# Relative-position attention block, then a Fourier-filter block, each with an MLP

A Trainium2 kernel in raw Bass, and a series of changes to it. Each change is traced through the code, then its result is given.

Each of the five engines runs its own program, and semaphores alone order them. For each of 12 heads the tensor engine walks 54 key steps: `scores` fills banks 3 to 6, the scalar engine takes the exponential, and `values` accumulates in bank 7. Between these steps, ring units in banks 0 to 2 compute the row maxima of coming query groups and transpose finished outputs, and the vector engine drains them. SP refills the two-slot buffers `ka`, `qc`, `kc` and `qv` from DRAM and carries the negated maxima through `m_d`. Later phases run projection and MLPs in chunks of four token tiles, and the Fourier filter in those chunks and in groups of five frequencies.

## The inputs

The reference program's inputs, by name, type and shape:

~~~text
x: float32 [1, 48, 48, 192]
L0_conv_qkv_w: float32 [192, 576]
L0_conv_qkv_b: float32 [576]
L0_conv_proj_w: float32 [192, 192]
L0_conv_proj_b: float32 [192]
L0_conv_rel_pos_h: float32 [95, 16]
L0_conv_rel_pos_w: float32 [95, 16]
L0_conv_ln1_g: float32 [192]
L0_conv_ln1_b: float32 [192]
L0_conv_ln2_g: float32 [192]
L0_conv_ln2_b: float32 [192]
L0_conv_mlp_w1: float32 [192, 768]
L0_conv_mlp_b1: float32 [768]
L0_conv_mlp_w2: float32 [768, 192]
L0_conv_mlp_b2: float32 [192]
L1_conv_g1: float32 [192]
L1_conv_be1: float32 [192]
L1_conv_g2: float32 [192]
L1_conv_be2: float32 [192]
L1_conv_w1: float32 [8, 24, 24, 2]
L1_conv_b1: float32 [8, 24, 2]
L1_conv_w2: float32 [8, 24, 24, 2]
L1_conv_b2: float32 [8, 24, 2]
L1_conv_fc1_w: float32 [192, 768]
L1_conv_fc1_b: float32 [768]
L1_conv_fc2_w: float32 [768, 192]
L1_conv_fc2_b: float32 [192]
~~~

## The kernel

This version passes the check below. Parts that the changes do not touch are left out, as marked.

~~~python
from contextlib import ExitStack
import concourse.bass as bass
from concourse import mybir
F32 = mybir.dt.float32
F16 = mybir.dt.float16
ALU = mybir.AluOpType
ACT = mybir.ActivationFunctionType
AX = mybir.AxisListType.X
ds = bass.ds
S = 48
N = S * S
C = 192
C2 = C // 2
NH = 12
HD = C // NH
SCALE = HD ** -0.5
T = 96
NT = N // T
CT = 4
NC = NT // CT
CW = CT * T
HID = 4 * C
HM = HID // 128
KT = N // 128
QW = 2 * CW
NQ = N // QW
STEPS = NQ * KT
GS = STEPS // NQ
MP = 5
MW = 464
GT = KT // NQ
GU = GT * MP
LEAD = 15
H3 = 3
OR = 6
OT = S // OR
KF = S // 2 + 1
NB = 8
BS = C // NB
R3 = S // 3
NV = 9
QR = 3 * HD + 4 * R3
LAM = 0.01
KG = 5
G = KF // KG
EPS = 1e-5
WS = 256.0
def chunks(eng, body):
    body(0, True)
    body(1, True)
    with eng.Fori(2, NC - 1) as c:
        body(c, True)
    body(NC - 1, False)
def wait_used(eng, sem, count):
    if not (isinstance(count, int) and count <= 0):
        eng.wait_ge(sem, count)
def norm_chunk(dve, nc, src, stats, mv, rstd, dst, sem, n, dst_free, beside_root=lambda: None):
    dve.nop(nofuse=True)
    for t in range(CT):
# ... lines 60 to 66 left out
    dve.wait_ge(sem["mean"], n + 1)
    nc.vector.tensor_scalar(rstd[:, 0, :], mv[:, :, 1], EPS, None, ALU.add).then_inc(sem["var"], 1)
    beside_root()
    dve.wait_ge(sem["rstd"], n + 1)
# ... lines 71 to 75 left out
def norm_root(pool, nc, rstd, sem, n):
    pool.wait_ge(sem["var"], n + 1)
    nc.gpsimd.tensor_tensor(rstd[:, 1, :], rstd[:, 0, :], rstd[:, 2, :], ALU.pow).then_inc(sem["rstd"], 1)
def build(nc, d, out):
    ctx = ExitStack()
    with ctx:
        def sb(name, shape, dt=F32, where=ctx):
            return where.enter_context(nc.sbuf_tensor(name, shape, dt))
        def sem(name):
            return ctx.enter_context(nc.semaphore(name))
        def norm_sems(name):
            return {k: sem(f"{name}_{k}") for k in ("stats", "mean", "var", "rstd", "out")}
        kq_d = nc.dram_tensor("kq_d", (2, 2, C, N), F16).ap()
        qw_d = nc.dram_tensor("qw_d", (2, C, N), F16).ap()
        rel_d = nc.dram_tensor("rel_d", (2, NH, S, 2, N), F16).ap()
        m_d = nc.dram_tensor("m_d", (2, QW), F16).ap()
        u1_d = nc.dram_tensor("u1_d", (S, 2, KF, C), F32).ap()
        u2_d = nc.dram_tensor("u2_d", (S, 2, KF, C), F32).ap()
# ... lines 94 to 169 left out
        ps = ctx.enter_context(nc.psum_tensor("ps", [128, 8, 512], F32))
# ... lines 171 to 266 left out
        NCONST = [0]
        FIRST = 16 * 5
        def load(eng, dst, src):
            eng.dma_start(dst, src, allow_slow_non_contiguous=True).then_inc(consts, 16)
            NCONST[0] += 16
        def load_weights(eng):
            load(eng, w_proj[:, :, :], d["L0_conv_proj_w"].rearrange("(k p) n -> p k n", p=C2))
            for i, bu in enumerate(("L0_conv_mlp_b1", "L1_conv_fc1_b")):
                load(eng, b_up[i][:, :], d[bu].rearrange("(m p) -> p m", p=128))
            load(eng, gain[1][:, :], d["L0_conv_ln2_g"].rearrange("(k p) -> p k", p=C2))
            load(eng, shift[1][:, :], d["L0_conv_ln2_b"].rearrange("(k p) -> p k", p=C2))
            load(eng, gain[2][:, :], d["L1_conv_g2"].rearrange("(k p) -> p k", p=C2))
            load(eng, shift[2][:, :], d["L1_conv_be2"].rearrange("(k p) -> p k", p=C2))
            for i, nm in enumerate(("L0_conv_proj_b", "L0_conv_mlp_b2", "L1_conv_g1", "L1_conv_be1", "L1_conv_fc2_b")):
                load(eng, rows[:, i, :], d[nm].rearrange("(o c) -> o c", o=1).to_broadcast([T, C]))
        def load_transforms(eng):
            load(eng, dft_w[:, :], d["c_dft_w"])
            load(eng, idft_w[:, :], d["c_idft_w"])
            load(eng, dft_h[:, :, :], d["c_dft_h"])
            load(eng, f_b1[:, :, :].rearrange("p r k -> p (r k)"), d["f_b1"].rearrange("r (k p) -> p (r k)", p=C2))
            for r in range(2):
                load(eng, f_b2[r * S:(r + 1) * S, :], d["f_b2"][r:r + 1, :].to_broadcast([S, C]))
        def load_filters(eng, layer):
            eng.wait_ge(fw_zero, 1)
            for b in range(NB):
                p0 = (b % 4) * BS
                load(eng, f_w[p0:p0 + BS, layer, b // 4, :, p0:p0 + BS],
                     d["f_w"][layer, :, b].rearrange("r k o -> k r o"))
        def wait_consts(eng):
            eng.wait_ge(consts, ALL_CONSTS)
        ALL_CONSTS = 16 * (1 + 4 + 2 + 5 + 3 + 1 + 2 + 2 * NB)
        assert GU * 6 == 2 * GS * 5
        GROUP_K = LEAD % 5 + 5
        STORES = (16 * 4, 16 * 2)
        def units(first, last):
            at = {x: [] for x in range(2 * STEPS)}
            for x in range(2 * STEPS):
# ... lines 304 to 313 left out
        def chunk_of(x, c):
            return x[:, ds(c, 1), :, :, :].rearrange("p o k l t -> p (o k) l t")
        def is_at(n, head):
            return isinstance(n, int) and n == head
        def units_of(n):
            return units(is_at(n, 0), is_at(n, NH - 1))
        def flat(n):
            return [u for x in range(2 * STEPS) for u in units_of(n)[x]]
        before = [("max", 0, k) for k in range(GU)] + [("max", 1, k) for k in range(LEAD)]
        before.insert(GU + GROUP_K, ("mt", 0, 0))
        U_HEAD = len(flat(1))
        U_ALL = len(before) + len(flat(0)) + (NH - 2) * U_HEAD + len(flat(NH - 1)) + 1
        PAIRS = STEPS // 2
        def units_before(n):
            return len(before) + (0 if is_at(n, 0) else n * U_HEAD - 1)
        def units_to(n, kind, group):
            return units_before(n) + [u[:2] for u in flat(n)].index((kind, group)) + 1
        FREE_BANK = 2
        M_STEP = 13
        def ring_slot(n, p, u):
            if is_at(n, NH - 1) and flat(n)[u][:2] == ("out", 1):
                return FREE_BANK
            return (len(before) + (0 if is_at(n, 0) else p * U_HEAD - 1) + u) % RING
        def s4(p, s):
            return (p * STEPS + s) % 4
        RING = 3
        assert U_HEAD % RING == 0 and MW * (MP - 1) < N <= MW * MP <= 512 * MP
        POOL_TILES = 4
        AT_SLOT, PROJECT_SLOT, NORM_SLOT = 64, 72, 92
# ... lines 343 to 351 left out
        def _(sp):
            def load_x(c):
                wait_used(sp, ln1["out"], c - 1)
                sp.dma_start(xin2[c % 2][:, :, :], x_t[:, c * CT:(c + 1) * CT, :]).then_inc(x_in[c % 2], 16)
            def load_q96(k, c2):
                cols = slice(2 * c2 * CW, 2 * (c2 + 1) * CW)
                for r, part in enumerate((0, 1, 0)):
                    src = (kq_d[1, part], qw_d[part])[k][:, cols].rearrange("(x m) t -> m x t", m=2 * HD)
                    dst = q96[k][2 * HD * r:2 * HD * (r + 1), :, :, cols].rearrange("p g i t -> p (g i) t")
                    sp.dma_start(dst, src).then_inc(qw_in if k else qh_in[c2], 16)
            def load_q_rows(c2):
                for c in (2 * c2, 2 * c2 + 1):
                    sp.wait_ge(kq_out[c % 2], 64 * (c // 2 + 1))
                load_q96(0, c2)
            def load_q_columns(c2):
                for c in (2 * c2, 2 * c2 + 1):
                    sp.wait_ge(kqw_out[c % 2], 32 * (c // 2 + 1))
                load_q96(1, c2)
            def first(dst, src):
                sp.dma_start(dst, src, allow_slow_non_contiguous=True).then_inc(first_in, 16)
            load_x(0)
            first(w_qkv[0:C2, :, :], d["L0_conv_qkv_w"].rearrange("(k p) n -> p k n", p=C2))
# ... lines 374 to 379 left out
            for c in range(NC):
# ... lines 381 to 383 left out
                for i in range(4):
                    dst = kq_d[i // 2, :, (i % 2) * C2:(i % 2 + 1) * C2, c * CW:(c + 1) * CW]
                    sp.dma_start(dst.rearrange("l p t -> p l t"), khl[:, c % 2, i, :, :]).then_inc(kq_out[c % 2], 16)
                if c in (2, 4):
                    load_q_rows(c // 2 - 1)
                sp.wait_ge(qw_ok, c * 2 + 2)
                for i in range(2):
                    dst = qw_d[:, i * C2:(i + 1) * C2, c * CW:(c + 1) * CW]
                    sp.dma_start(dst.rearrange("l p t -> p l t"), khlw[:, c % 2, i, :, :]).then_inc(kqw_out[c % 2], 16)
                if c in (2, 4):
                    load_q_columns(c // 2 - 1)
            load_q_rows(NC // 2 - 1)
            load_q_columns(NC // 2 - 1)
            sp.dma_start(sel[:, :, :], d["c_sel"]).then_inc(sel_in, 16)
            def load_c(n, p, step=None):
                parts = [(qc[0:HD, p, :], kq_d[1, 0:1, ds(n * HD, HD), :]),
                         (kc[0:HD, p, :], kq_d[0, 0:1, ds(n * HD, HD), :])]
                for ab in range(2):
                    parts.append((qc[HD + ab * S:HD + (ab + 1) * S, p, :], rel_d[ab, ds(n, 1), :, 0, :]))
                for i, (dst, src) in enumerate(parts):
                    if step is not None:
                        sp.wait_ge(s_ps, step + i)
                    sp.dma_start(dst, src.rearrange("o p t -> (o p) t")).then_inc(c_in[p], 16)
            def load_k(n, p, step=None):
                for r, part in enumerate((0, 0, 1)):
                    if step is not None:
                        sp.wait_ge(s_ps, step + r)
                    sp.dma_start(ka[r * HD:(r + 1) * HD, p, :],
                                 kq_d[0, part:part + 1, ds(n * HD, HD), :].rearrange("o p t -> (o p) t"))\
                      .then_inc(k_in[p], 16)
            def load_qv(n, q, b, step=None):
                def rows(ab, i):
                    return rel_d[ab, ds(n, 1), i * R3:(i + 1) * R3, :, q * QW:(q + 1) * QW]\
                        .rearrange("o r h t -> (r h) o t").to_broadcast([2 * R3, 3, QW])
                v3 = qv[:, b, :, :].rearrange("p (i j) t -> p i j t", j=3)
                parts = [(qv[r * HD:(r + 1) * HD, b, :, :],
                          kq_d[1, part:part + 1, ds(n * HD, HD), q * QW:(q + 1) * QW]
                          .rearrange("o p t -> p o t").to_broadcast([HD, NV, QW]))
                         for r, part in enumerate((0, 1, 0))]
                for i in range(3):
                    r = 3 * HD
                    parts.append((v3[r:r + 2 * R3, i, :, :], rows(0, i)))
                    r += 2 * R3
                    parts.append((v3[r:r + 2 * R3, :, i, :], rows(1, i)))
                for i, (dst, src) in enumerate(parts):
                    if step is not None:
                        wait_used(sp, s_ps, step + i)
                    sp.dma_start(dst, src).then_inc(qv_in[b], 16)
            def m_through_dram(n, p, q, count):
                b = (p + q) % 2
                sp.wait_ge(unit_ok, count)
                sp.dma_start(m_d[b].rearrange("(k t) -> k t", t=128), mneg[:, :]).then_inc(m_out, 16)
                sp.wait_ge(m_out, 16 * (n * NQ + q + 1))
                sp.dma_start(qv[QR:QR + 1, b, :, :],
                             m_d[b:b + 1, :].unsqueeze(1).to_broadcast([1, NV, QW])).then_inc(qv_in[b], 16)
            def period(n, p):
                last = is_at(n, NH - 1)
                for q in range(1, NQ):
                    step = n * STEPS + (q - 1) * GS
                    load_qv(n, q, (p + q) % 2, step)
                    m_through_dram(n, p, q, units_to(n, "mt", q))
                    if q == 1 and not last:
                        load_k(n + 1, 1 - p, step + M_STEP)
                    if q == 2 and not last and not is_at(n, NH - 2):
                        load_c(n + 2, p, step + M_STEP)
                    if is_at(n, 0) and q == 1:
                        load_weights(sp)
                    if is_at(n, 0) and q == 2:
                        load_transforms(sp)
                    if is_at(n, 1):
                        load_filters(sp, q - 1)
                if last:
                    return
                load_qv(n + 1, 0, 1 - p, n * STEPS + (NQ - 1) * GS)
                m_through_dram(n + 1, 1 - p, 0, units_to(n, "mt", NQ))
            def store_rel(s, cols):
                heads = rel_d[s % 2, 2 * H3 * (s // 2):2 * H3 * (s // 2 + 1)]
                for hl in range(2):
                    sp.dma_start(heads[:, :, hl, cols].rearrange("(i e) r t -> (e r) i t", e=2),
                                 stage[s % 2][hl][:, :, cols]).then_inc(q_out[s % 2], 16)
            for s in range(4):
                if s == 3:
                    sp.wait_ge(q_out[0], 2 * STORES[0])
                    for p in range(2):
                        sp.dma_start(kc[HD:HD + 2 * S, p, :], d["c_onehot_c"]).then_inc(onehot_in[1], 16)
                    sp.wait_ge(q_out[1], STORES[1])
                    load_c(0, 0)
                if s % 2 == 0:
                    for half in range(2):
                        sp.wait_ge(op_lo, s * OT + (half + 1) * OT // 2)
                        store_rel(s, slice(half * N // 2, (half + 1) * N // 2))
                else:
# ... lines 476 to 478 left out
            for p in range(2):
# ... lines 480 to 484 left out
                sp.dma_start(ka[QR:QR + 1, p, :], d["c_onehot"][4 * R3:4 * R3 + 1, :]).then_inc(onehot_in[0], 16)
            load_k(0, 0)
            load_qv(0, 0, 0)
            m_through_dram(0, 0, 0, before.index(("mt", 0, 0)) + 1)
            load_c(1, 1)
            for i, (up, dn) in enumerate((("L0_conv_mlp_w1", "L0_conv_mlp_w2"), ("L1_conv_fc1_w", "L1_conv_fc2_w"))):
                sp.dma_start(w_up_f[i][:, :, :], d[up].rearrange("(k p) n -> p k n", p=C2)).then_inc(w_mlp_in, 16)
                sp.dma_start(w_dn_f[i][:, :, :], d[dn].rearrange("(k p) n -> p k n", p=128)).then_inc(w_mlp_in, 16)
            def two_periods(i):
                period(2 * i, 0)
                period(2 * i + 1, 1)
            for i in range(NH // 2 - 1):
                two_periods(i)
            period(NH - 2, 0)
            period(NH - 1, 1)
            def load_xr(c):
                wait_used(sp, xb_ok, c)
                sp.dma_start(xin[:, :, :], x_t[:, ds(c * CT, CT), :]).then_inc(xr_in, 16)
            u1_t = u1_d.rearrange("(t a) r k c -> (a r k) t c", a=2)
            u2_t = u2_d.rearrange("(t a) r k c -> (a r k) t c", a=2)
            def store_u1(c):
                sp.wait_ge(u_ok, c + 1)
                sp.dma_start(u1_t[:, ds(c * CT, CT), :], u_sb[:, :, :]).then_inc(u_out, 16)
# ... lines 508 to 516 left out
            def f_load(g):
                for r in range(2):
                    sp.dma_start(f_in[r * S:(r + 1) * S, g % 2, :, :],
                                 u1_d[:, r, ds(g * KG, KG), :]).then_inc(f_in_ok[g % 2], 16)
# ... lines 521 to 533 left out
            def load_u2(c):
                wait_used(sp, iw_ps, c)
                sp.dma_start(u_sb[:, :, :], u2_t[:, ds(c * CT, CT), :]).then_inc(u2_in, 16)
            def store_out(c):
                sp.wait_ge(up1["sum"], c + 1)
                sp.dma_start(out_t[:, ds(c * CT, CT), :], y_sb[:, :, :]).then_inc(y_out, 16)
# ... lines 540 to 549 left out
        def _(pool):
# ... lines 551 to 581 left out
            def copy_v(n, p):
                nc.gpsimd.tensor_copy(v_ext[:, p, :, 0:HD],
                                      v_all[:, ds(n, 1), :, :].rearrange("p o j c -> p (o j) c")).then_inc(v_in, 1)
# ... lines 585 to 587 left out
            for w in w_up_f + w_dn_f:
                nc.gpsimd.tensor_scalar(w[:, :, :], w[:, :, :], WS, None, ALU.mult).then_inc(w_scaled, 1)
            pool.wait_ge(w_scaled, 4)
            for i in range(2):
                for f, hi in ((w_up_f[i], w_up[i][:, :, 0, :]), (w_dn_f[i], w_dn[i][:, 0, :, :])):
                    nc.gpsimd.tensor_copy(hi, f[:, :, :]).then_inc(w_hi, 1)
            pool.wait_ge(w_hi, 4)
            for i in range(2):
                for f, hi, lo in ((w_up_f[i], w_up[i][:, :, 0, :], w_up[i][:, :, 1, :]),
                                  (w_dn_f[i], w_dn[i][:, 0, :, :], w_dn[i][:, 1, :, :])):
                    nc.gpsimd.tensor_tensor(lo, f[:, :, :], hi, ALU.subtract).then_inc(w_pair, 1)
            for i in range(1, NH // 2):
                for p in range(2):
                    pool.wait_ge(pv_ps, (2 * i + p - 1) * PAIRS)
                    copy_v(2 * i + p, p)
            wait_consts(pool)
            def lo_of_hidden(c, sems, tiles=range(HM)):
                for m in tiles:
                    pool.wait_ge(sems["hi"], c * HM + m + 1)
                    nc.gpsimd.tensor_tensor(hid[:, m, 1, :], hid_f[:, m, :], hid[:, m, 0, :],
                                            ALU.subtract).then_inc(sems["lo"], 1)
            def residual(c):
# ... lines 610 to 629 left out
            def skip(c):
                pool.wait_ge(h1_ok, c + 1)
                nc.gpsimd.tensor_tensor(r3[:, ds(c * CT, CT), :], h1[:, :, :], y_sb[:, :, :],
                                        ALU.add).then_inc(r3_ok, 1)
# ... lines 634 to 647 left out
        def _(act):
# ... lines 649 to 659 left out
            def in_key_order(x):
                return x.rearrange("p (j a b) -> p a j b", j=3, b=R3)
# ... lines 662 to 672 left out
            def table_hi(i):
                act.wait_ge(rel_in, 240)
                nc.scalar.activation(rel_hi[i][:, :, :], rel[i][:, :, :], ACT.Copy).then_inc(rel_h16, 1)
# ... lines 676 to 703 left out
            def attn_chunk(c):
                wait_used(act, at_ps, c)
                nc.scalar.activation(at_c[:, :, :], attn[:, ds(c * CT, CT), :], ACT.Copy).then_inc(at_ok, 1)
            def attn_transposed(c, bank=4):
                act.wait_ge(at_ps, c + 1)
                wait_used(act, pr_ps, c)
                nc.scalar.activation(at_t[:, :, :], ps[0:C2, bank:bank + 2, 0:CW], ACT.Copy).then_inc(att_ok, 1)
            def norm_transposed(c, i, ps_sem, done, bank=4):
                act.wait_ge(ps_sem, c + 1)
                wait_used(act, x_lo, c + i * NC)
                for k in range(2):
                    nc.scalar.activation(xnt_f[:, k, :], ps[0:C2, bank + k, 0:CW], ACT.Identity,
                                         bias=shift[1 + i][:, k:k + 1], scale=gain[1 + i][:, k:k + 1])\
                      .then_inc(done, 1)
                act.wait_ge(done, 2 * c + 2)
                nc.scalar.activation(chunk_of(xnt_all, c)[:, :, 0, :], xnt_f[:, :, :], ACT.Copy).then_inc(x_hi, 1)
            def period(n, p):
                for s in range(STEPS):
                    act.wait_ge(s_ps, n * STEPS + s + 1)
                    if not (is_at(n, 0) and s < 4):
                        act.wait_ge(pv_ps, n * PAIRS + (s - 4) // 2 + 1)
                    nc.scalar.activation(prob[:, s4(p, s), :].rearrange("p (a b) -> p a b", a=2),
                                         ps[:, 3 + 2 * (s % 2):5 + 2 * (s % 2), 0:CW],
                                         ACT.Exp).then_inc(p_ok, 1)
                    if s == 1 and not is_at(n, 0):
                        out_group(n - 1, 1 - p, NQ - 1)
                    elif s % GS == 1 and s > 1:
                        out_group(n, p, s // GS - 1)
                    if is_at(n, NH - 1):
                        if s == AT_SLOT // 2 - 3:
                            act.wait_ge(unit_ok, units_to(n, "out", 0))
                            attn_chunk(0)
                        if s == AT_SLOT // 2 + 1:
                            attn_transposed(0, 0)
                        if s == NORM_SLOT // 2 + 1:
                            norm_transposed(0, 0, t2_ps, xn2_ok, 0)
            def out_group(n, p, q):
                par = (NQ * p + q) % 2
                act.wait_ge(pv_ps, n * PAIRS + (q + 1) * (GS // 2))
                if q == 2:
                    act.wait_ge(unit_ps, units_to(n, "out", 0))
                elif q == 1 and not is_at(n, 0):
                    act.wait_ge(unit_ps, units_to(n, "out", -1))
                elif q == 0 and not is_at(n, 0):
                    act.wait_ge(unit_ps, units_to(n - 1, "out", 1))
                nc.scalar.activation(o_sb[:, par, :], ps[:, 7, 0:CW], ACT.Copy).then_inc(o_ok, 1)
            period(0, 0)
            period(1, 1)
            for i in range(1, NH // 2 - 1):
                period(2 * i, 0)
                period(2 * i + 1, 1)
            wait_consts(act)
            nc.scalar.activation(f_wn[:, :, :], f_w[:, 0, :, 1, :], ACT.Copy, scale=-1.0).then_inc(fw_neg, 1)
            period(NH - 2, 0)
            period(NH - 1, 1)
            out_group(NH - 1, 1, NQ - 1)
            def gelus(c, i, sems, between):
                wait_used(act, sems["lo"], c * HM)
                def hi(m):
                    act.wait_ge(sems["act"], c * HM + m + 1)
                    nc.scalar.activation(hid[:, m, 0, :], hid_f[:, m, :], ACT.Copy).then_inc(sems["hi"], 1)
                for m in range(HM):
                    if m == 2:
# ... lines 767 to 826 left out
        def _(pe):
            def mm(o, l, r, start=True, stop=True):
                return nc.tensor.matmul(o, l, r, start=start, stop=stop)
            def mm_quarters(bank, w, l, r):
                for c in range(0, 128, 32):
                    ins = nc.tensor.matmul(ps[c:c + 32, bank, 0:w], l[:, c:c + 32], r, start=True, stop=True,
                                           tile_position=(0, c))
                return ins
            def transposes(src, bank):
                for k in range(2):
                    for t in range(CT):
                        ins = nc.tensor.transpose(ps[0:C2, bank + k, t * T:(t + 1) * T],
                                                  src[:, t, k * C2:(k + 1) * C2], ident[0:T, 0:T])
                return ins
            pe.wait_ge(first_in, FIRST)
            def transpose_chunk(c):
# ... lines 843 to 883 left out
            for s in range(4):
                for i in range(OT):
                    if s == 0:
                        pe.wait_ge(qh_in[(OR * (i + 1) - 1) // 16], 48)
                    elif s == 1 and i == 0:
                        pe.wait_ge(qw_in, 48 * NC // 2)
                    op_tile(s, i)
            pe.wait_ge(op_lo, 4 * OT)
            pe.wait_ge(onehot_in[1], 32)
            def ring_unit(n, p, unit, count, slot):
                kind, group, k = unit
                other = group // NQ % 2 if group > 0 else 0
                hp, q = (p + other) % 2, group % NQ
                if kind == "max" and q == 0 and k == 0:
                    pe.wait_ge(c_in[hp], 64 * ((n // 2) + 1 + (p if other else 0)))
                if not (isinstance(count, int) and count < RING):
                    ends = is_at(n, NH - 1) and kind == "out" and group > 0
                    pe.wait_ge(unit_ok, count - (0 if ends else RING - 1))
                if kind == "max":
                    qt, w = q * GT + k // MP, k % MP * MW
                    end = min(w + MW, N)
                    mm_quarters(slot, end - w, qc[0:HD + 2 * S, hp, qt * 128:(qt + 1) * 128],
                                kc[0:HD + 2 * S, hp, w:end]).then_inc(unit_ps, 1)
                elif kind == "mt":
                    pe.wait_ge(mx_red, n * NQ + group + 1)
                    nc.tensor.matmul(ps[0:GT, slot, 0:128], mx[:, q * GT:(q + 1) * GT], ident[:, :],
                                     start=True, stop=True, tile_position=(0, 0)).then_inc(unit_ps, 1)
                else:
                    pe.wait_ge(o_ok, n * NQ + group + 1)
                    for t in range(CT):
                        for c in range(0, T, 32):
                            ins = nc.tensor.matmul(ps[c:c + 32, slot, t * 2 * (HD + 1):(t + 1) * 2 * (HD + 1)],
                                                   o_sb[:, (NQ * p + group) % 2, t * T + c:t * T + c + 32],
                                                   sel[:, :, :].rearrange("p h c -> p (h c)"), start=True,
                                                   stop=True, tile_position=(0, c))
                    ins.then_inc(unit_ps, 1)
            def attn_transposed(c, bank=4):
                pe.wait_ge(at_ok, c + 1)
                wait_used(pe, xn2_ok, 2 * c)
                transposes(at_c, bank).then_inc(at_ps, 1)
            def project(c, bank=6):
                pe.wait_ge(att_ok, c + 1)
                for t in range(CT):
                    for k in range(2):
                        ins = mm(ps[0:T, bank + t // 2, (t % 2) * C:(t % 2 + 1) * C],
                                 at_t[:, k, t * T:(t + 1) * T], w_proj[:, k, :], start=(k == 0), stop=(k == 1))
                ins.then_inc(pr_ps, 1)
            def norm_transposed(c, norm, done, bank=4):
                pe.wait_ge(norm["out"], c + 1)
                transposes(xh2[0], bank).then_inc(done, 1)
            for u, unit in enumerate(before):
                ring_unit(0, 0, unit, u, u % RING)
            pe.wait_ge(v_one, 1)
            pe.wait_ge(onehot_in[0], 160)
            pe.wait_ge(sel_in, 16)
            def scores(n, p, s, j):
                k0, q = (s % GS) * 128, s // GS
                if j == 0 and (s >= 2 or not is_at(n, 0)):
                    pe.wait_ge(p_ok, n * STEPS + s - 1)
                v = (2 - s % GS // 6) * 3 + 2 - s % 3
                if s % GS == 0 and j == 0:
                    pe.wait_ge(qv_in[(p + q) % 2], 160 * (3 * (n // 2) + (3 * p + q) // 2 + 1))
                ins = mm_quarters(3 + 2 * (s % 2) + j, CW, ka[0:QR + 1, p, k0:k0 + 128],
                                  qv[0:QR + 1, (p + q) % 2, v, j * CW:(j + 1) * CW])
                if j == 1:
                    ins.then_inc(s_ps, 1)
            def values(n, p, s):
                q = s // GS
                pe.wait_ge(p_ok, n * STEPS + s + 2)
                if s % GS == 0 and not (is_at(n, 0) and q == 0):
                    pe.wait_ge(o_ok, n * NQ + q)
                for e in range(2):
                    for j in range(2):
                        r = 32 * (2 * e + j)
                        ins = nc.tensor.matmul(ps[r:r + 32, 7, 0:CW], v_ext[:, p, (s + e) % GS, :],
                                               prob[:, s4(p, s + e), j * CW:(j + 1) * CW],
                                               start=(s % GS == 0), stop=(s % GS == GS - 2),
                                               tile_position=(0, r))
                ins.then_inc(pv_ps, 1)
            def period(n, p):
                at, u = units_of(n), 0
                pe.wait_ge(k_in[p], 48 * ((n // 2) + 1))
                def slot_units(x):
                    nonlocal u
                    if is_at(n, NH - 1):
                        if x == AT_SLOT:
                            pe.wait_ge(unit_ok, units_before(n) + u)
                            attn_transposed(0, 0)
                        if x == PROJECT_SLOT:
                            project(0, 0)
                        if x == NORM_SLOT:
                            pe.wait_ge(x1_ok, 1)
                            norm_transposed(0, ln2, t2_ps, 0)
                    for unit in at[x]:
                        ring_unit(n, p, unit, units_before(n) + u, ring_slot(n, p, u))
                        u += 1
                for s in range(0, STEPS, 2):
                    scores(n, p, s, 0)
                    scores(n, p, s, 1)
                    slot_units(2 * s)
                    scores(n, p, s + 1, 0)
                    slot_units(2 * s + 1)
                    scores(n, p, s + 1, 1)
                    slot_units(2 * s + 2)
                    if s == 0 and not is_at(n, 0):
                        values(n - 1, 1 - p, STEPS - 2)
                    if s == 0:
                        pe.wait_ge(v_in, n + 1)
                    else:
                        values(n, p, s - 2)
                    slot_units(2 * s + 3)
            period(0, 0)
            period(1, 1)
            for i in range(1, NH // 2 - 1):
                period(2 * i, 0)
                period(2 * i + 1, 1)
            wait_consts(pe)
            period(NH - 2, 0)
            period(NH - 1, 1)
            values(NH - 1, 1, STEPS - 2)
            def up(c, i, sems, before_tile):
                x = chunk_of(xnt_all, c)
                def hi_products(m):
                    wait_used(pe, sems["act"], c * HM + m - 1 if m > 1 or not is_at(c, 0) else 0)
                    for k in range(2):
                        for part in range(2):
                            mm(ps[:, m % 2, 0:CW], w_up[i][:, k, part, m * 128:(m + 1) * 128], x[:, k, 0, :],
                               start=(k == 0 and part == 0), stop=False)
                def lo_products(m):
# ... lines 1013 to 1027 left out
            def down(c, i, sems, half_way):
                def hi_products(t, tiles):
                    for m in tiles:
                        for part in range(2):
                            mm(down_tile(t), hid[:, m, 0, t * T:(t + 1) * T], w_dn[i][:, part, m, :],
                               start=(m == 0 and part == 0), stop=False)
                def lo_products(t):
                    for m in range(HM):
                        ins = mm(down_tile(t), hid[:, m, 1, t * T:(t + 1) * T], w_dn[i][:, 0, m, :],
                                 start=False, stop=(m == HM - 1))
                    return ins
                def down_tile(t):
                    return ps[0:T, 2 + t // 2, (t % 2) * C:(t % 2 + 1) * C]
                pe.wait_ge(sems["hi"], (c + 1) * HM - 1)
                wait_used(pe, sems["sum"], c)
                for t in (0, 2):
                    hi_products(t, range(HM - 1))
                pe.wait_ge(sems["hi"], (c + 1) * HM)
                for t in (0, 2):
                    hi_products(t, range(HM - 1, HM))
                pe.wait_ge(sems["lo"], (c + 1) * HM)
                for t in (0, 2):
                    lo_products(t)
                half_way()
                for t in (1, 3):
                    hi_products(t, range(HM))
                    ins = lo_products(t)
                ins.then_inc(sems["dn_ps"], 1)
            def dft(c):
                pe.wait_ge(h1_ok, c + 1)
                for j in range(2):
                    ins = mm(ps[0:4 * KF, 6 + j, 0:2 * C], dft_w[:, :],
                             h1[:, 2 * j:2 * j + 2, :].rearrange("p t c -> p (t c)"))
                ins.then_inc(fw_ps, 1)
            def block0(c, more):
# ... lines 1063 to 1068 left out
                if is_at(c, 0):
                    pe.wait_ge(unit_ok, U_ALL)
                else:
                    if more:
                        pe.wait_ge(x1_ok, c + 2)
                    else:
                        pe.wait_ge(u_ok, c - 1)
                    dft(c - 1)
                down(c, 0, up0, lambda: norm_transposed(c + 1, ln2, t2_ps) if more else None)
            pe.wait_ge(w_pair, 4)
            chunks(pe, block0)
            pe.wait_ge(u_ok, NC - 1)
            dft(NC - 1)
            def transform(g):
                pe.wait_ge(f_in_ok[g % 2], 32 * (g // 2 + 1))
                wait_used(pe, fx_ok, g)
                for k in range(2):
                    for f in range(KG):
                        ins = mm(ps[0:C2, k, f * 2 * S:(f + 1) * 2 * S], f_in[:, g % 2, f, k * C2:(k + 1) * C2],
                                 dft_h[:, 0, :])
                ins.then_inc(fh_ps, 1)
# ... lines 1090 to 1099 left out
            def layer2(g):
                pe.wait_ge(fr_ok, g + 1)
                wait_used(pe, fu_ok, g)
                for f in range(KG):
                    for k in range(2):
                        o = ps[0:2 * S, 4 + f // 2, (f % 2) * C + k * C2:(f % 2) * C + (k + 1) * C2]
                        mm(o, f_a[:, k, f, :, :].rearrange("p r h -> p (r h)"), f_w[:, 1, k, 0, :], stop=False)
                        ins = mm(o, f_r[:, k, f, :, :].rearrange("p r h -> p (r h)"), f_w[:, 1, k, 1, :],
                                 start=False)
                ins.then_inc(f2_ps, 1)
            def inverse(g):
                pe.wait_ge(fo_ok, g + 1)
                for j in range(-(-KG // 2)):
                    w = min(2, KG - 2 * j)
                    ins = mm(ps[0:2 * S, 4 + j, 0:w * C], dft_h[:, 1, :],
                             f_o[:, 2 * j:2 * j + w, :].rearrange("p f c -> p (f c)"))
                ins.then_inc(fi_ps, 1)
# ... lines 1117 to 1121 left out
                layer1(g)
                if g > 0:
                    inverse(g - 1)
                if g + 1 < G:
                    transform(g + 1)
                layer2(g)
            inverse(G - 1)
            def inverse_w(c):
                pe.wait_ge(u2_in, 16 * (c + 1))
                wait_used(pe, x3_ok, c)
                for j in range(2):
                    ins = mm(ps[0:T, 6 + j, 0:2 * C], idft_w[:, :],
                             u_sb[:, 2 * j:2 * j + 2, :].rearrange("p t c -> p (t c)"))
                ins.then_inc(iw_ps, 1)
            def block1(c, more):
                up(c, 1, up1, {2: lambda: inverse_w(c + 1)} if more else {})
                down(c, 1, up1, lambda: norm_transposed(c + 1, ln4, t4_ps) if more else None)
            pe.wait_ge(fu_ok, G)
            inverse_w(0)
            norm_transposed(0, ln4, t4_ps)
            chunks(pe, block1)
        @block.vector
        def _(dve):
            def norm1(c):
                dve.wait_ge(x_in[c % 2], 16 * (c // 2 + 1))
                norm_chunk(dve, nc, xin2[c % 2], stats, mv, rstd, xh2[c % 2], ln1, c,
                           lambda: wait_used(dve, t1_ps, c - 1))
# ... lines 1149 to 1180 left out
            def lo_of_input(c, i):
                dve.wait_ge(x_hi, i * NC + c + 1)
                x = chunk_of(xnt_all, c)
                nc.vector.tensor_tensor(x[:, :, 1, :], xnt_f[:, :, :], x[:, :, 0, :], ALU.subtract).then_inc(x_lo, 1)
            def projected(c, bank=6):
                dve.wait_ge(pr_ps, c + 1)
                dve.wait_ge(xb_ok, c + 1)
# ... lines 1188 to 1192 left out
                norm_chunk(dve, nc, x1_c, stats, mv, rstd, xh2[0], ln2, c,
                           lambda: wait_used(dve, t2_ps, c))
            def ring_unit(n, p, unit, count, slot):
                kind, group, k = unit
                q = group % NQ
                dve.wait_ge(unit_ps, count + 1)
                if kind == "max":
                    if k == 0:
                        wait_used(dve, mx_red, 0 if is_at(n, 0) and group < NQ else n * NQ + group - 2)
                    nc.vector.tensor_reduce(mx_p[:, q * GT + k // MP, k % MP:k % MP + 1], ps[:, slot, 0:min(MW, N - k % MP * MW)], AX,
                                            ALU.max).then_inc(unit_ok, 1)
                    if k == GU - 1:
                        dve.wait_ge(unit_ok, count + 1)
                        nc.vector.tensor_reduce(mx[:, q * GT:(q + 1) * GT], mx_p[:, q * GT:(q + 1) * GT, :], AX,
                                                ALU.max).then_inc(mx_red, 1)
                elif kind == "mt":
                    if not (is_at(n, 0) and group == 0):
                        dve.wait_ge(m_out, 16 * (n * NQ + group))
                    nc.vector.tensor_scalar(mneg[:, :], ps[0:GT, slot, 0:128], -1.0, None,
                                            ALU.mult).then_inc(unit_ok, 1)
                else:
                    o = ps[0:T, slot, 0:2 * CT * (HD + 1)].rearrange("p (t h c) -> p h t c", h=2, c=HD + 1)
                    r = rden[:, :].rearrange("p (h t) -> p h t", h=2)
                    head = n - 1 if group < 0 else n
                    dve.wait_ge(unit_ok, count)
                    nc.vector.reciprocal(r, o[:, :, :, HD]).then_inc(den_ok, 1)
                    dve.wait_ge(den_ok, n * NQ + group + 1)
                    a = attn[:, 2 * CT * q:2 * CT * (q + 1), ds(head * HD, HD)]
                    nc.vector.tensor_tensor(a.rearrange("p (h t) c -> p h t c", h=2), o[:, :, :, 0:HD],
                                            r.unsqueeze(3).to_broadcast([T, 2, CT, HD]),
                                            ALU.mult).then_inc(unit_ok, 1)
            def period(n, p):
                for u, unit in enumerate(flat(n)):
                    if is_at(n, NH - 1) and unit[:2] == ("out", 1):
                        projected(0, 0)
                    ring_unit(n, p, unit, units_before(n) + u, ring_slot(n, p, u))
            for u, unit in enumerate(before):
                ring_unit(0, 0, unit, u, u % RING)
            period(0, 0)
            period(1, 1)
            for i in range(1, NH // 2 - 1):
                period(2 * i, 0)
                period(2 * i + 1, 1)
            period(NH - 2, 0)
            period(NH - 1, 1)
            lo_of_input(0, 0)
            ring_unit(NH - 1, 1, ("out", NQ - 1, 0), U_ALL - 1, FREE_BANK)
            wait_consts(dve)
            def mlp_sum(c, sems, res_ok, free):
# ... lines 1242 to 1285 left out
            def inverse(c, beside_root):
                dve.wait_ge(iw_ps, c + 1)
                x3_c = x1[:, ds(c * CT, CT), :]
                nc.vector.tensor_tensor(x3_c.rearrange("p (a b) c -> p a (b c)", a=2), ps[0:T, 6:8, 0:2 * C],
                                        r3[:, ds(c * CT, CT), :].rearrange("p (a b) c -> p a (b c)", a=2),
                                        ALU.add).then_inc(x3_ok, 1)
                dve.wait_ge(x3_ok, c + 1)
                norm_chunk(dve, nc, x3_c, stats, mv, rstd, xh2[0], ln4, c,
                           lambda: wait_used(dve, t4_ps, c), beside_root)
                lo_of_input(c, 1)
# ... lines 1296 to 1305 left out
_FLAT = ("L0_conv_qkv_w", "L0_conv_proj_w", "L0_conv_proj_b", "L0_conv_ln1_g", "L0_conv_ln1_b", "L0_conv_ln2_g",
# ... lines 1307 to 1353 left out
def kernel(**inputs):
# ... lines 1355 to 1371 left out
    d = {k: nc.dram_tensor(f"in_{k}", a.shape, mybir.dt.from_np(a.dtype), kind="ExternalInput").ap()
         for k, a in arrays.items()}
    out = nc.dram_tensor("out_0", (N, C), F32, kind="ExternalOutput").ap()
# ... lines 1375 to 1378 left out
~~~

## The check

Each version is built for the chip and then run in the instruction-level simulator with its race detector on. The run must end, and the outputs must be finite and agree with the reference within bounds. A version can fail by a data race (a PSUM bank conflict among them), a semaphore race, a deadlock, NaN or inf, wrong values, a read of memory that it has not written, or a refusal by the build. The simulator fills memory that was never written with NaN and refuses most reads of bytes that still belong to an earlier tile.

## Change 1, to the kernel above

~~~diff
--- before.py
+++ after.py
@@ -329,7 +329,6 @@
         def units_to(n, kind, group):
             return units_before(n) + [u[:2] for u in flat(n)].index((kind, group)) + 1
         FREE_BANK = 2
-        M_STEP = 13
         def ring_slot(n, p, u):
             if is_at(n, NH - 1) and flat(n)[u][:2] == ("out", 1):
                 return FREE_BANK
@@ -395,23 +394,19 @@
             load_q_rows(NC // 2 - 1)
             load_q_columns(NC // 2 - 1)
             sp.dma_start(sel[:, :, :], d["c_sel"]).then_inc(sel_in, 16)
-            def load_c(n, p, step=None):
+            def load_c(n, p):
                 parts = [(qc[0:HD, p, :], kq_d[1, 0:1, ds(n * HD, HD), :]),
                          (kc[0:HD, p, :], kq_d[0, 0:1, ds(n * HD, HD), :])]
                 for ab in range(2):
                     parts.append((qc[HD + ab * S:HD + (ab + 1) * S, p, :], rel_d[ab, ds(n, 1), :, 0, :]))
-                for i, (dst, src) in enumerate(parts):
-                    if step is not None:
-                        sp.wait_ge(s_ps, step + i)
+                for dst, src in parts:
                     sp.dma_start(dst, src.rearrange("o p t -> (o p) t")).then_inc(c_in[p], 16)
-            def load_k(n, p, step=None):
+            def load_k(n, p):
                 for r, part in enumerate((0, 0, 1)):
-                    if step is not None:
-                        sp.wait_ge(s_ps, step + r)
                     sp.dma_start(ka[r * HD:(r + 1) * HD, p, :],
                                  kq_d[0, part:part + 1, ds(n * HD, HD), :].rearrange("o p t -> (o p) t"))\
                       .then_inc(k_in[p], 16)
-            def load_qv(n, q, b, step=None):
+            def load_qv(n, q, b):
                 def rows(ab, i):
                     return rel_d[ab, ds(n, 1), i * R3:(i + 1) * R3, :, q * QW:(q + 1) * QW]\
                         .rearrange("o r h t -> (r h) o t").to_broadcast([2 * R3, 3, QW])
@@ -425,9 +420,7 @@
                     parts.append((v3[r:r + 2 * R3, i, :, :], rows(0, i)))
                     r += 2 * R3
                     parts.append((v3[r:r + 2 * R3, :, i, :], rows(1, i)))
-                for i, (dst, src) in enumerate(parts):
-                    if step is not None:
-                        wait_used(sp, s_ps, step + i)
+                for dst, src in parts:
                     sp.dma_start(dst, src).then_inc(qv_in[b], 16)
             def m_through_dram(n, p, q, count):
                 b = (p + q) % 2
@@ -439,13 +432,11 @@
             def period(n, p):
                 last = is_at(n, NH - 1)
                 for q in range(1, NQ):
-                    step = n * STEPS + (q - 1) * GS
-                    load_qv(n, q, (p + q) % 2, step)
+                    wait_used(sp, s_ps, n * STEPS + (q - 1) * GS)
+                    load_qv(n, q, (p + q) % 2)
+                    if q == 1 and not last:
+                        load_k(n + 1, 1 - p)
                     m_through_dram(n, p, q, units_to(n, "mt", q))
-                    if q == 1 and not last:
-                        load_k(n + 1, 1 - p, step + M_STEP)
-                    if q == 2 and not last and not is_at(n, NH - 2):
-                        load_c(n + 2, p, step + M_STEP)
                     if is_at(n, 0) and q == 1:
                         load_weights(sp)
                     if is_at(n, 0) and q == 2:
@@ -454,7 +445,10 @@
                         load_filters(sp, q - 1)
                 if last:
                     return
-                load_qv(n + 1, 0, 1 - p, n * STEPS + (NQ - 1) * GS)
+                if not is_at(n, NH - 2):
+                    load_c(n + 2, p)
+                sp.wait_ge(s_ps, n * STEPS + (NQ - 1) * GS)
+                load_qv(n + 1, 0, 1 - p)
                 m_through_dram(n + 1, 1 - p, 0, units_to(n, "mt", NQ))
             def store_rel(s, cols):
                 heads = rel_d[s % 2, 2 * H3 * (s // 2):2 * H3 * (s // 2 + 1)]
@@ -895,7 +889,7 @@
                 other = group // NQ % 2 if group > 0 else 0
                 hp, q = (p + other) % 2, group % NQ
                 if kind == "max" and q == 0 and k == 0:
-                    pe.wait_ge(c_in[hp], 64 * ((n // 2) + 1 + (p if other else 0)))
+                    pe.wait_ge(c_in[hp], 64 * (n // 2 + 1 + (p if other else 0)))
                 if not (isinstance(count, int) and count < RING):
                     ends = is_at(n, NH - 1) and kind == "out" and group > 0
                     pe.wait_ge(unit_ok, count - (0 if ends else RING - 1))
@@ -962,7 +956,7 @@
                 ins.then_inc(pv_ps, 1)
             def period(n, p):
                 at, u = units_of(n), 0
-                pe.wait_ge(k_in[p], 48 * ((n // 2) + 1))
+                pe.wait_ge(k_in[p], 48 * (n // 2 + 1))
                 def slot_units(x):
                     nonlocal u
                     if is_at(n, NH - 1):
~~~

The change drops the per-DMA `s_ps` waits in `load_c`, `load_k` and `load_qv`, keeps one wait per group, and moves `load_k` ahead of `m_through_dram` and `load_c` after the q loop. Two things are to be checked: whether `load_k(n + 1, 1 - p)` starts only after head n - 1's last read of `ka`, and whether `load_c(n + 2, p)` starts only after head n's last read of `qc` and `kc`.

`load_k(n + 1, 1 - p)` writes rows 0 to 47 of `ka` slot `1 - p`, last read by the scores of head n - 1. Each step adds one to `s_ps`, 54 per head. SP first runs `wait_used(sp, s_ps, n * STEPS + (q - 1) * GS)`, which is 54n at q = 1. The Trainium skill, page "TensorE: Matmul & The Clock Gate", states that matmuls complete in program order, so 54n means head n - 1 has finished reading. At n = 0 there is no wait, and slot 1 has had no reader. The `qv` loads alternate two buffers, and 54n, 54n + 18 and 54n + 36 each end the previous use of the buffer being refilled.

`load_c(n + 2, p)` writes the slot that head n's "max" groups 0 to 2 read. SP arrives there after `m_through_dram` for q = 2, which waits on `unit_ok` for ("mt", 2). PE issues that unit after `mx_red` reaches 3n + 3, and `mx_red` gains one per group, after its thirtieth unit is reduced. Group 2 is therefore fully read. PE first needs head n + 2 in period n + 1, so the later load closes no circle.

Verdict: it passes the check.

Result: the version passed the check.

## Change 2, on top of change 1

This one passes the check and is taken as given; a later change starts from it.

~~~diff
--- before.py
+++ after.py
@@ -889,7 +889,7 @@
                 other = group // NQ % 2 if group > 0 else 0
                 hp, q = (p + other) % 2, group % NQ
                 if kind == "max" and q == 0 and k == 0:
-                    pe.wait_ge(c_in[hp], 64 * (n // 2 + 1 + (p if other else 0)))
+                    pe.wait_ge(c_in[hp], 64 * ((n // 2) + 1 + (p if other else 0)))
                 if not (isinstance(count, int) and count < RING):
                     ends = is_at(n, NH - 1) and kind == "out" and group > 0
                     pe.wait_ge(unit_ok, count - (0 if ends else RING - 1))
@@ -956,7 +956,7 @@
                 ins.then_inc(pv_ps, 1)
             def period(n, p):
                 at, u = units_of(n), 0
-                pe.wait_ge(k_in[p], 48 * (n // 2 + 1))
+                pe.wait_ge(k_in[p], 48 * ((n // 2) + 1))
                 def slot_units(x):
                     nonlocal u
                     if is_at(n, NH - 1):
~~~

## Change 3, on top of change 2

~~~diff
--- before.py
+++ after.py
@@ -45,6 +45,10 @@
 G = KF // KG
 EPS = 1e-5
 WS = 256.0
+def rounds(eng, count, body):
+    body(0)
+    with eng.Fori(1, count) as c:
+        body(c)
 def chunks(eng, body):
     body(0, True)
     body(1, True)
@@ -487,8 +491,7 @@
             def two_periods(i):
                 period(2 * i, 0)
                 period(2 * i + 1, 1)
-            for i in range(NH // 2 - 1):
-                two_periods(i)
+            rounds(sp, NH // 2 - 1, two_periods)
             period(NH - 2, 0)
             period(NH - 1, 1)
             def load_xr(c):
@@ -590,7 +593,7 @@
                 for f, hi, lo in ((w_up_f[i], w_up[i][:, :, 0, :], w_up[i][:, :, 1, :]),
                                   (w_dn_f[i], w_dn[i][:, 0, :, :], w_dn[i][:, 1, :, :])):
                     nc.gpsimd.tensor_tensor(lo, f[:, :, :], hi, ALU.subtract).then_inc(w_pair, 1)
-            for i in range(1, NH // 2):
+            with pool.Fori(1, NH // 2) as i:
                 for p in range(2):
                     pool.wait_ge(pv_ps, (2 * i + p - 1) * PAIRS)
                     copy_v(2 * i + p, p)
@@ -743,7 +746,7 @@
                 nc.scalar.activation(o_sb[:, par, :], ps[:, 7, 0:CW], ACT.Copy).then_inc(o_ok, 1)
             period(0, 0)
             period(1, 1)
-            for i in range(1, NH // 2 - 1):
+            with act.Fori(1, NH // 2 - 1) as i:
                 period(2 * i, 0)
                 period(2 * i + 1, 1)
             wait_consts(act)
@@ -889,7 +892,7 @@
                 other = group // NQ % 2 if group > 0 else 0
                 hp, q = (p + other) % 2, group % NQ
                 if kind == "max" and q == 0 and k == 0:
-                    pe.wait_ge(c_in[hp], 64 * ((n // 2) + 1 + (p if other else 0)))
+                    pe.wait_ge(c_in[hp], 64 * (heads_like(n, p) + 1 + (p if other else 0)))
                 if not (isinstance(count, int) and count < RING):
                     ends = is_at(n, NH - 1) and kind == "out" and group > 0
                     pe.wait_ge(unit_ok, count - (0 if ends else RING - 1))
@@ -925,6 +928,9 @@
             def norm_transposed(c, norm, done, bank=4):
                 pe.wait_ge(norm["out"], c + 1)
                 transposes(xh2[0], bank).then_inc(done, 1)
+            def heads_like(n, p):
+                return half[0] if half[0] is not None else n // 2
+            half = [None]
             for u, unit in enumerate(before):
                 ring_unit(0, 0, unit, u, u % RING)
             pe.wait_ge(v_one, 1)
@@ -936,7 +942,7 @@
                     pe.wait_ge(p_ok, n * STEPS + s - 1)
                 v = (2 - s % GS // 6) * 3 + 2 - s % 3
                 if s % GS == 0 and j == 0:
-                    pe.wait_ge(qv_in[(p + q) % 2], 160 * (3 * (n // 2) + (3 * p + q) // 2 + 1))
+                    pe.wait_ge(qv_in[(p + q) % 2], 160 * (3 * heads_like(n, p) + (3 * p + q) // 2 + 1))
                 ins = mm_quarters(3 + 2 * (s % 2) + j, CW, ka[0:QR + 1, p, k0:k0 + 128],
                                   qv[0:QR + 1, (p + q) % 2, v, j * CW:(j + 1) * CW])
                 if j == 1:
@@ -956,7 +962,7 @@
                 ins.then_inc(pv_ps, 1)
             def period(n, p):
                 at, u = units_of(n), 0
-                pe.wait_ge(k_in[p], 48 * ((n // 2) + 1))
+                pe.wait_ge(k_in[p], 48 * (heads_like(n, p) + 1))
                 def slot_units(x):
                     nonlocal u
                     if is_at(n, NH - 1):
@@ -988,9 +994,11 @@
                     slot_units(2 * s + 3)
             period(0, 0)
             period(1, 1)
-            for i in range(1, NH // 2 - 1):
+            with pe.Fori(1, NH // 2 - 1) as i:
+                half[0] = i
                 period(2 * i, 0)
                 period(2 * i + 1, 1)
+            half[0] = None
             wait_consts(pe)
             period(NH - 2, 0)
             period(NH - 1, 1)
@@ -1224,7 +1232,7 @@
                 ring_unit(0, 0, unit, u, u % RING)
             period(0, 0)
             period(1, 1)
-            for i in range(1, NH // 2 - 1):
+            with dve.Fori(1, NH // 2 - 1) as i:
                 period(2 * i, 0)
                 period(2 * i + 1, 1)
             period(NH - 2, 0)
~~~

The change turns the unrolled head loops of all five engines into `Fori` loops, with `rounds` for SP and `heads_like` supplying the halved head index on the tensor engine. Two things are to be checked: whether `heads_like(n, p)` equals `n // 2` at every wait on `c_in`, `k_in` and `qv_in`, and whether counts and `is_at` branches traced with a symbolic head hold for every iteration.

PE's `Fori(1, NH // 2 - 1)` gives i = 1 to 4, traced with `half[0] = i` for heads 2i and 2i + 1, both of which halve to i. Outside it `half[0]` is `None` and n is the integer 0, 1, 10 or 11, so `n // 2` itself is used; the `before` units come after `half = [None]`. The waits then match the loads: `k_in[p]` at 48(i + 1) is i + 1 loads of three DMAs. `c_in` adds one load of 64 for the look-ahead from an odd head. `qv_in` counts three loads per buffer for every pair of heads.

The upper bound is exclusive, as in `chunks`, where `body(NC - 1)` follows `Fori(2, NC - 1)`. PE, ACT, DVE and SP loop over heads 2 to 9, Pool over 2 to 11; `rounds` gives SP the integer 0 first. `is_at` is false for a symbolic head, and heads 2 to 9 are none of 0, 1, 10 and 11. `units_before` is linear from head 1 on. `ring_slot` uses p for n, valid because `U_HEAD % RING == 0`; `s4` may too, since 2 × 54 is a multiple of 4.

Verdict: it passes the check.

Result: the version passed the check.

## Change 4, on top of change 1

~~~diff
--- before.py
+++ after.py
@@ -889,7 +889,7 @@
                 other = group // NQ % 2 if group > 0 else 0
                 hp, q = (p + other) % 2, group % NQ
                 if kind == "max" and q == 0 and k == 0:
-                    pe.wait_ge(c_in[hp], 64 * (n // 2 + 1 + (p if other else 0)))
+                    pe.wait_ge(c_in[hp], 64 * ((n // 2) + 1 + (p if other else 0)))
                 if not (isinstance(count, int) and count < RING):
                     ends = is_at(n, NH - 1) and kind == "out" and group > 0
                     pe.wait_ge(unit_ok, count - (0 if ends else RING - 1))
@@ -936,7 +936,7 @@
                     pe.wait_ge(p_ok, n * STEPS + s - 1)
                 v = (2 - s % GS // 6) * 3 + 2 - s % 3
                 if s % GS == 0 and j == 0:
-                    pe.wait_ge(qv_in[(p + q) % 2], 160 * (3 * (n // 2) + (3 * p + q) // 2 + 1))
+                    pe.wait_ge(qv_in[(p + q) % 2], 160 * (3 * n // 2 + (3 * p + q) // 2 + 1))
                 ins = mm_quarters(3 + 2 * (s % 2) + j, CW, ka[0:QR + 1, p, k0:k0 + 128],
                                   qv[0:QR + 1, (p + q) % 2, v, j * CW:(j + 1) * CW])
                 if j == 1:
~~~

The change parenthesises `n // 2` in the `c_in` wait and writes `3 * n // 2` for `3 * (n // 2)` in the `qv_in` wait of `scores`. Two things are to be checked: whether the `c_in` count still matches the `load_c` calls made for each head, and whether the `qv_in` count, for even and odd n, is exactly what the loads issued ahead of those scores supply.

`//` binds tighter than `+`, so `64 * ((n // 2) + 1 + ...)` computes what the version it starts from computed. Head n is load n // 2 + 1 of its `c_in` slot, and the look-ahead to head n + 1 needs one load more only when p = 1. That wait is unchanged.

Each `qv` load adds 160: nine DMAs and the `m_d` row. Loads alternate buffers, so buffer 1 receives (head 0, q = 1), then (1, 0), then (1, 2). For even n, `3 * n // 2` equals `3 * (n // 2)`. For n = 1 it is 1 instead of 0, so at q = 0 the wait on `qv_in[1]` is 160 × (1 + 1 + 1) = 480, while (1, 0) brings the count to 320.

PE stops there, at the first scores of head 1, ahead of every ring unit of that period. The missing 160 comes from `load_qv(1, 2, 1)` and its `m_d` row. SP must first leave `m_through_dram(1, 1, 1, ...)`, which waits on `unit_ok` for head 1's ("mt", 1), and then see `s_ps` at 72. Both need PE to pass this wait, so the circle is closed.

Verdict: it deadlocks.

Result: the version deadlocked.

~~~text
DeadlockException: Deadlock detected!
simulate(): machine quiescent with 60 timeline(s) still parked — deadlock:
  core 0 I-1000: parked on DeviceAcquire { device: Engine { engine: Pool, component: WAIT_STAGE }, role: OTHER, parts: DeviceParts { mask: 65535, mode: 0 } }
  core 0 I-1002: parked on DeviceAcquire { device: Engine { engine: Pool, component: WAIT_STAGE }, role: OTHER, parts: DeviceParts { mask: 65535, mode: 0 } }
  core 0 I-1004: parked on DeviceAcquire { device: Engine { engine: Pool, component: WAIT_STAGE }, role: OTHER, parts: DeviceParts { mask: 65535, mode: 0 } }
  core 0 I-1006: parked on DeviceAcquire { device: Engine { engine: Pool, component: WAIT_STAGE }, role: OTHER, parts: DeviceParts { mask: 65535, mode: 0 } }
[cut]
~~~

## Change 5, to the kernel above

~~~diff
--- before.py
+++ after.py
@@ -832,6 +832,9 @@
                     ins = nc.tensor.matmul(ps[c:c + 32, bank, 0:w], l[:, c:c + 32], r, start=True, stop=True,
                                            tile_position=(0, c))
                 return ins
+            def stay_awake(count, bank, x):
+                for _ in range(count):
+                    mm(ps[:, bank, 0:CW], x[:, 0:128], x[:, 0:CW])
             def transposes(src, bank):
                 for k in range(2):
                     for t in range(CT):
@@ -992,6 +995,7 @@
                     else:
                         values(n, p, s - 2)
                     slot_units(2 * s + 3)
+            stay_awake(22, 7, kc[0:HD + 2 * S, 0, :])
             period(0, 0)
             period(1, 1)
             for i in range(1, NH // 2 - 1):
@@ -1078,7 +1082,9 @@
             pe.wait_ge(w_pair, 4)
             chunks(pe, block0)
             pe.wait_ge(u_ok, NC - 1)
+            stay_awake(34, 4, hid[:, 0, 0, :])
             dft(NC - 1)
+            stay_awake(44, 4, hid[:, 0, 0, :])
             def transform(g):
                 pe.wait_ge(f_in_ok[g % 2], 32 * (g // 2 + 1))
                 wait_used(pe, fx_ok, g)
@@ -1125,7 +1131,9 @@
                 if g + 1 < G:
                     transform(g + 1)
                 layer2(g)
+            stay_awake(14, 3, hid[:, 0, 0, :])
             inverse(G - 1)
+            stay_awake(42, 3, hid[:, 0, 0, :])
             def inverse_w(c):
                 pe.wait_ge(u2_in, 16 * (c + 1))
                 wait_used(pe, x3_ok, c)
@@ -1138,7 +1146,9 @@
                 down(c, 1, up1, lambda: norm_transposed(c + 1, ln4, t4_ps) if more else None)
             pe.wait_ge(fu_ok, G)
             inverse_w(0)
+            stay_awake(30, 3, hid[:, 0, 0, :])
             norm_transposed(0, ln4, t4_ps)
+            stay_awake(8, 3, hid[:, 0, 0, :])
             chunks(pe, block1)
         @block.vector
         def _(dve):
~~~

The change adds `stay_awake`, a run of matmuls whose results nothing uses, reading `kc[0:HD + 2 * S, 0, :]` before the first `period` and `hid[:, 0, 0, :]` around later steps. Two things are to be checked: whether those parts of `kc` and `hid` are written and not being overwritten when read, and whether banks 7, 4 and 3 hold nothing still to be read at each call.

`kc` slot 0 is written on rows 0 to 15 by `load_c(0, 0)` and on 16 to 111 by the one-hot load; `HD + 2 * S` is 112. PE has waited for `c_in[0]` at 64 and `onehot_in[1]` at 32. The next writer, `load_c(2, 0)`, follows SP's wait on `unit_ok` for head 0's ("mt", 2), which PE issues after the 22 matmuls. For `hid[:, 0, 0, :]`, `down` of chunk 5 waited for `sems["hi"]` at 36. Its next writer needs `up` products of `block1`, issued after the last `stay_awake`.

Bank 7 is free: `op_lo` has reached 32, ring units use banks 0 to 2, and `values` restarts it with `start=(s % GS == 0)`. Bank 4 last held transposed chunk 5, read before `xnt_all` gained that chunk, from which `down`'s awaited tiles came; `layer2` restarts it. Bank 3's `down` tiles were summed before `dft(NC - 1)` passed `h1_ok` at 6, and `layer2(G - 1)` had waited for `fr_ok` at 5. `inverse`, `inverse_w` and `norm_transposed` use banks 4 to 7, so bank 3 next matters to `block1`'s `down`, which starts afresh.

Verdict: it passes the check.

Result: the version passed the check.
